# A change to a kernel

A Trainium2 kernel in raw Bass. Each change is traced through the code before it is run; then its result is given, and at the end why.

## The inputs

From the reference program:

~~~python
kernel_name = 'mk_conv_seq_d2_conv_nchw1024_r4_e644af'
~~~

The reference program's inputs, by name, type and shape:

~~~text
x: float32 [4, 256, 16, 16]
L0_conv_w1: float32 [64, 256, 1, 1]
L0_conv_gn1_scale: float32 [64]
L0_conv_gn1_bias: float32 [64]
L0_conv_w_off: float32 [27, 64, 3, 3]
L0_conv_b_off: float32 [27]
L0_conv_w2: float32 [64, 64, 3, 3]
L0_conv_gn2_scale: float32 [64]
L0_conv_gn2_bias: float32 [64]
L0_conv_w3: float32 [256, 64, 1, 1]
L0_conv_gn3_scale: float32 [256]
L0_conv_gn3_bias: float32 [256]
L1_conv_w1: float32 [64, 256, 1, 1]
L1_conv_peg_w: float32 [64, 1, 3, 3]
L1_conv_peg_b: float32 [64]
L1_conv_w2: float32 [64, 64, 3, 3]
L1_conv_w3: float32 [256, 64, 1, 1]
L1_conv_bn1_g: float32 [64]
L1_conv_bn1_b: float32 [64]
L1_conv_bn1_m: float32 [64]
L1_conv_bn1_v: float32 [64]
L1_conv_bn2_g: float32 [64]
L1_conv_bn2_b: float32 [64]
L1_conv_bn2_m: float32 [64]
L1_conv_bn2_v: float32 [64]
L1_conv_bn3_g: float32 [256]
L1_conv_bn3_b: float32 [256]
L1_conv_bn3_m: float32 [256]
L1_conv_bn3_v: float32 [256]
~~~

## The kernel

This version passes the check below. Parts that the changes do not touch are left out, as marked.

~~~python
from contextlib import ExitStack
import concourse.bass as bass
from concourse import mybir
P = 128
B, C, H, W = 4, 256, 16, 16
HALVES = 2
B2 = B // HALVES
N = H * W
CB = 64
TAPS = 9
OFF = 3 * TAPS
OFF_ROWS = 32
CH = C // P
PIX = B2 * N
NQ = N // P
T = B2 * NQ
ROWS_Q = H // NQ
PER_SLOT = 3
SLOT_OF = (1, 2, 0)
TURNS = TAPS // PER_SLOT
TAPS_A = 5
BANK = 512
V_MAIN = BANK // CB
UNITS = T * HALVES
ROOT_AT, NORMALISE_AT = 20, 22
WHOLE = UNITS - HALVES
THIRDS = tuple((i, j) for i in range(WHOLE) for j in range(TURNS)) + tuple(
    (WHOLE + h, j) for j in range(TURNS) for h in range(HALVES))
def third_after(t, k):
    return THIRDS.index((HALVES * t + 1, k // PER_SLOT)) + 1
def products_before(i, j):
    return i + 1 if i < WHOLE else WHOLE + HALVES * j + i - WHOLE + 1
HP, WP = H + 2, W + 2
EPS = 1e-5
QMAX = float(2 ** 15 - 1)
LEAST_MAX = 1e-12
ROUND = 1.5 * 2.0 ** 23
SQRT2 = 1.4142135623730951
LEAST_POWER = 2.0 ** -14
# ... lines 40 to 44 left out
ALU = mybir.AluOpType
ACT = mybir.ActivationFunctionType
AX_X = mybir.AxisListType.X
(V_GN1S, V_GN1B, V_GN2S, V_GN2B, V_GN3S, V_GN3B, V_PEGB, V_BOFF, V_BNG, V_BNB, V_BNM, V_BNV) = (
    0, 1, 2, 3, 4, 8, 12, 13, 14, 18, 22, 26)
V_COLS = 30
Q_W1, Q_PEG, Q_W2, Q_W3 = 0, CH * CB, CH * CB + TAPS, CH * CB + TAPS + TAPS * CB
Q_COLS = Q_W3 + C
C_FOLD, C_COORD, C_ID, C_AVG8, C_DEV8 = 0, CB, CB + H, CB + H + P, CB + H + 2 * P
C_COLS = C_DEV8 + P
PIECES = ((0, 0, 0, 2), (0, 1, 0, 2), (1, 0, 0, 2), (1, 1, 0, 2))
IDLE = (7, 2, 3, 4, 8, 5, 1, 7, 7, 5, 0, 6, 0, 6, 0, 2, 0, 3)
def build(nc, x, first, pairs, consts, woff, grid, w2, w3, wq, out):
    with ExitStack() as ctx:
        def sb(name, shape, dt=F32):
            return ctx.enter_context(nc.sbuf_tensor(name, shape, dt))
        def ps(name, shape):
            return ctx.enter_context(nc.psum_tensor(name, shape, F32))
        def sem(name):
            return ctx.enter_context(nc.semaphore(name))
# ... lines 65 to 67 left out
        vec = first_sb[:, CH * CB:CH * CB + V_COLS]
# ... lines 69 to 78 left out
        w2_sb = sb("w2_sb", [P, TAPS * CB])
# ... lines 80 to 86 left out
        feat_flat = sb("feat_flat", [P, PIX])
        om_sb = sb("om_sb", [P, PIX])
        omt_sb = sb("omt_sb", [P, B2, NQ, HALVES, OFF_ROWS])
# ... lines 90 to 96 left out
        SIZE = CH * PIX * HALVES
        def pieces(t):
            return t.rearrange("p (c b h n) -> p c b h n", c=CH, b=B2, h=HALVES)
# ... lines 100 to 119 left out
        bn_std = sb("bn_std", [P, 4])
        bn_inv = sb("bn_inv", [P, 4])
        bn_off = sb("bn_off", [P, 4])
# ... lines 123 to 131 left out
        bn_minus = sb("bn_minus", [P, 2])
        bn_mul = sb("bn_mul", [P, 4])
        slot = [ps(f"slot{i}", [P, 2 * BANK]) for i in range(3)]
        acc = [ps(f"acc{b2}", [P, BANK]) for b2 in range(B2)]
        small = [slot[2][:, BANK * b2:BANK * b2 + BANK] for b2 in range(B2)]
        first_in, pairs_in, consts_in, woff_in, grid_in, w2_in, w3_in, wq_in, stored = (
            sem(n) for n in ("first_in", "pairs_in", "consts_in", "woff_in", "grid_in", "w2_in", "w3_in", "wq_in", "stored"))
# ... lines 139 to 142 left out
        bn_std_ready = sem("bn_std_ready")
# ... lines 144 to 150 left out
        gn_ready = sem("gn_ready")
        feat_ready = sem("feat_ready")
        flat_ready = sem("flat_ready")
        om_done = sem("om_done")
        om_ready = sem("om_ready")
        om_rest_ready = sem("om_rest_ready")
        omt_done = sem("omt_done")
        omt_ready = sem("omt_ready")
        mask_ready = sem("mask_ready")
        diff_ready = sem("diff_ready")
# ... lines 161 to 163 left out
        hats_ready = sem("hats_ready")
        v_done = sem("v_done")
        v_ready = sem("v_ready")
        g_ready = sem("g_ready")
        turned = sem("turned")
# ... lines 169 to 181 left out
        lo_ready = sem("lo_ready")
        hi_ready = sem("hi_ready")
        qconv_done = sem("qconv_done")
        raw_ready = sem("raw_ready")
        act_ready = sem("act_ready")
        sum_ready = sem("sum_ready")
        half_ready = sem("half_ready")
        res_ready = sem("res_ready")
        chain = sem("dve_chain")
        block = ctx.enter_context(nc.Block())
        def window(tile, b2, k):
            dy, dx = k // 3, k % 3
            return tile[:, b2, dy:dy + H, dx:dx + W]
        def inner(tile, b2):
            return tile[:, b2, 1:1 + H, 1:1 + W]
        def image(t):
            return t.rearrange("p (y x) -> p y x", y=H)
        def conv3_out(c, h, b2):
            if b2 == 1 and c == 0:
                return acc[h][:, 0:N]
            bank = c * (1 - b2)
            return slot[h][:, BANK * bank:BANK * bank + N]
        def vars_of(b2):
            return acc[0][:, 0:4] if b2 == 0 else slot[1][:, BANK:BANK + 4]
        def sums_of(n, b2):
            return acc[0][:, N:N + 8] if n == 3 else small[b2][:, 0:8]
        spread = [small[0][:, P + P * b2:2 * P + P * b2] for b2 in range(B2)]
        def rows(h):
            return slice(CB * h, CB * h + CB)
        def flat(t):
            return t.rearrange("p h n -> p (h n)")
        x_v = x.rearrange("(h b) (c p) n -> b c p h n", h=HALVES, c=CH)
        out_v = out.rearrange("(h b) (c p) n -> b c p h n", h=HALVES, c=CH)
        @block.sync
        def _(sp):
# ... lines 217 to 222 left out
            sp.dma_start(grid_sb[:], grid).then_inc(grid_in, 16)
            sp.dma_start(consts_sb[:], consts).then_inc(consts_in, 16)
            sp.dma_start(w2_sb[:], w2).then_inc(w2_in, 16)
            sp.dma_start(wq_sb[:], wq).then_inc(wq_in, 16)
            sp.dma_start(w3_sb[:], w3).then_inc(w3_in, 16)
# ... lines 228 to 234 left out
        def _(pool):
            nc.gpsimd.memset(feat[:], 0.0).then_inc(pads_zero, 1)
            for t in pads:
                nc.gpsimd.memset(t[:], 0.0).then_inc(pads_zero, 1)
            for b2 in range(B2):
                pool.wait_ge(feat_ready, b2 + 1)
                nc.gpsimd.tensor_copy(image(feat_flat[:, N * b2:N * b2 + N]), inner(feat, b2)).then_inc(flat_ready, 1)
            pool.wait_ge(wq_ready, 1)
            nc.gpsimd.tensor_tensor(
                pegq[:], fold.unsqueeze(1).to_broadcast([P, TAPS, CB]),
                wqb[:, Q_PEG:Q_PEG + TAPS].unsqueeze(2).to_broadcast([P, TAPS, CB]), ALU.mult).then_inc(placed, 1)
        @block.tensor
        def _(pe):
            def idle(n, bank):
                for _ in range(n):
                    nc.tensor.matmul(bank, zeros[:, 0:P], zeros[:], start=True, stop=True)
            spare = slot[1][:, BANK:2 * BANK]
            pe.wait_ge(zeros_ready, 1)
            idle(IDLE[0], spare)
            def conv1(b2):
                for c in range(CH):
                    pe.wait_ge(x_in[b2][c], 16)
                    for h in range(HALVES):
                        mm = nc.tensor.matmul(acc[b2][rows(h), 0:N], w1_sb[:, c, :], x_sb[:, c, b2, h, :],
                                              start=(c == 0), stop=(c == CH - 1))
                mm.then_inc(conv1_done, 1)
            def pair_sums(n, b2):
                pe.wait_ge(mv_ready, n)
                nc.tensor.matmul(sums_of(n, b2)[:, 0:2], avg2, mv[:, b2, 0, :], start=True, stop=True)
                nc.tensor.matmul(sums_of(n, b2)[:, 4:5], dev2, mv[:, b2, 0, 0:1], start=True, stop=True
                                 ).then_inc(sums_done, 1)
            pe.wait_ge(first_in, 16)
            conv1(0)
            idle(IDLE[1], spare)
            pe.wait_ge(pairs_in, 16)
            pair_sums(1, 0)
            conv1(1)
            idle(IDLE[2], spare)
            pair_sums(2, 1)
            def om_step(b2, s):
                for p in range(2):
                    k = s + TAPS_A * p
                    if k < TAPS:
                        mm = nc.tensor.matmul(slot[0][CB * p:CB * p + CB, BANK * b2:BANK * b2 + N],
                                              woff_sb[:, k, :], window(feat, b2, k), start=(s == 0),
                                              stop=(k in (TAPS_A - 1, TAPS - 1)))
                return mm
            def om_turn(b2):
                pe.wait_ge(om_ready, b2 + 1)
                pe.wait_ge(om_rest_ready, b2 + 1)
                for q in range(NQ):
                    at = N * b2 + P * q
                    mm = nc.tensor.matmul(slot[1][:, BANK * b2 + CB * q:BANK * b2 + CB * q + CB],
                                          om_sb[:, at:at + P], fold, start=True, stop=True)
                mm.then_inc(omt_done, 1)
            pe.wait_ge(woff_in, 16)
            for b2 in range(B2):
                pe.wait_ge(feat_ready, b2 + 1)
                for s in range(TAPS_A):
                    mm = om_step(b2, s)
                    if b2 == 1 and s == 1:
                        pe.wait_ge(consts_in, 16)
                        om_turn(0)
                mm.then_inc(om_done, 1)
            v_banks = [small[0], small[1], acc[0][:], acc[1][:]]
            pe.wait_ge(w2_in, 16)
            def make_v(i):
                b2, q, h = i // 4, i // 2 % 2, i % 2
                pe.wait_ge(flat_ready, b2 + 1)
                if i >= 4:
                    pe.wait_ge(v_ready, i - 3)
                at = N * b2 + P * q
                lhs = feat_flat[rows(h), at:at + P]
                nc.tensor.matmul(v_banks[i % 4], lhs, w2_sb[rows(h), 0:BANK], start=True, stop=True
                                 ).then_inc(v_done, 1)
            def make_last_v(i):
                b2, q, h = i // 4, i // 2 % 2, i % 2
                at = BANK * h + CB * (i // 2)
                return nc.tensor.matmul(slot[0][:, at:at + CB], feat_flat[rows(h), N * b2 + P * q:N * b2 + P * q + P],
                                        w2_sb[rows(h), BANK:TAPS * CB], start=True, stop=True)
            for i in range(4):
                make_v(i)
            om_turn(1)
            for i in range(4):
                make_last_v(i)
            for i in range(4, 2 * T):
                make_v(i)
                mm = make_last_v(i)
            mm.then_inc(v_done, 1)
            def turn(n):
                i, j = THIRDS[n]
                pe.wait_ge(g_ready, products_before(i, j))
                if n < TURNS:
                    pe.wait_ge(v_ready, (5, 6, 2 * T + 1)[n])
                else:
                    pe.wait_ge(g_copied, n - TURNS + 1)
                for k in range(PER_SLOT * j, PER_SLOT * j + PER_SLOT):
                    for q in range(NQ):
                        at = CB * (NQ * (k - PER_SLOT * j) + q)
                        for r in range(HALVES):
                            mm = nc.tensor.transpose(
                                slot[SLOT_OF[n % TURNS]][:, BANK * r + at:BANK * r + at + CB],
                                g_rows[i % 3][rows(r), k, ROWS_Q * q:ROWS_Q * q + ROWS_Q, :],
                                ident[rows(r), CB * r:CB * r + CB])
                mm.then_inc(turned, 1)
            def sample(t, first_tap, last_tap):
                b2, at = t // NQ, P * (t % NQ)
                for k in range(first_tap, last_tap + 1):
                    pe.wait_ge(g_copied, third_after(t, k))
                    for q in range(NQ):
                        for h in range(HALVES):
                            mm = nc.tensor.matmul(
                                acc[b2][rows(h), at:at + P], v_sb[:, B2 * h + b2, q, k, :],
                                g_cols[t][h][:, NQ * k + q, :],
                                start=(k == 0 and q == 0), stop=(k == TAPS - 1 and q == NQ - 1))
                return mm
            def turns(first, last):
                for n in range(first, last + 1):
                    turn(n)
            turns(0, 5)
            sample(0, 0, 4)
            turns(6, 8)
            sample(0, 5, 6)
            turns(9, 11)
            sample(0, 7, 8)
            sample(1, 0, 3)
            turns(12, 14)
            sample(1, 4, 6)
            turns(15, 17)
            sample(1, 7, 8).then_inc(sampled, 1)
            sample(2, 0, 3)
            turns(18, 20)
            pair_sums(3, 0)
            sample(2, 4, 6)
            turns(21, 23)
            sample(2, 7, 8)
            sample(3, 0, 1)
            def conv3(b2):
                pe.wait_ge(feat2_ready, b2 + 1)
                for c in range(CH):
                    if b2 == 1 and c == 1:
                        pe.wait_ge(norm3_ready, 2)
                    for h in range(HALVES):
                        mm = nc.tensor.matmul(conv3_out(c, h, b2), w3_sb[rows(h), h, P * c:P * c + P],
                                              feat2[rows(h), b2, :], start=True, stop=True)
                    mm.then_inc(conv3_done, 1)
            def eight_means(b2):
                pe.wait_ge(mv_ready, 4 + 2 * b2)
                nc.tensor.matmul(small[b2][:, 8:12], avg8, mv[:, b2, :, 0], start=True, stop=True)
                nc.tensor.matmul(small[b2][:, 12:16], dev8, mv[:, b2, :, 0], start=True, stop=True
                                 ).then_inc(sums_done, 1)
                nc.tensor.matmul(vars_of(b2), avg8, mv[:, b2, :, 1], start=True, stop=False,
                                 skip_group_check=True)
            def eight_vars(b2):
                pe.wait_ge(sq_ready, b2 + 1)
                nc.tensor.matmul(vars_of(b2), avg8, dev_sb[:, b2, :], start=False, stop=True,
                                 skip_group_check=True
                                 ).then_inc(sq_done, 1)
            def spread_max(n, b2):
                biased = n >= 3
                if biased:
                    pe.wait_ge(raw_ready, B2 * (n - 3) + b2 + 1)
                else:
                    pe.wait_ge(max_ready, B2 * (n - 1) + b2 + 1)
                nc.tensor.matmul(spread[b2] if biased else small[b2][:, P:2 * P],
                                 mx[:, n, b2:b2 + 1].to_broadcast([P, P]), ident, start=not biased, stop=True, is_transpose=not biased,
                                 skip_group_check=True).then_inc(max_spread, 1)
            def spread_bias(n):
                pe.wait_ge(quot_ready, CH * B2 + B2 * (n - 3) + 1)
                nc.tensor.matmul(small[0][:, P:P + B2 * P].rearrange("p (b n) -> p b n", b=B2),
                                 bn_off[:, n - 3:n - 2].to_broadcast([P, P]),
                                 ident.unsqueeze(1).to_broadcast([P, B2, P]),
                                 start=True, stop=False, skip_group_check=True)
# ... lines 408 to 428 left out
            for b2 in range(B2):
                for part, ready in ((n1_lo, lo_ready), (n1_hi, hi_ready)):
                    if part is n1_hi or b2 == 1:
                        idle(IDLE[14 + (part is n1_hi) + 2 * b2 - 1], spare)
                    for c in range(CH):
                        pe.wait_ge(ready, CH * b2 + c + 1)
                        for h in range(HALVES):
                            mm = nc.tensor.matmul(acc[b2][rows(h), 0:N], wqb[:, Q_W1 + CB * c:Q_W1 + CB * c + CB],
                                                  part[:, c, b2, h, :], start=(part is n1_lo and c == 0),
                                                  stop=(part is n1_hi and c == CH - 1))
                mm.then_inc(qconv_done, 1)
                if b2 == 1:
                    spread_max(2, 0)
# ... lines 442 to 444 left out
            def parts_ready(n, b2):
                pe.wait_ge(lo_ready, CH * B2 + HALVES * (B2 * (n - 2) + b2 + 1))
                pe.wait_ge(hi_ready, CH * B2 + HALVES * (B2 * (n - 2) + b2 + 1))
            def window_conv(weights, pad, n):
                spread_bias(n + 1)
                for b2 in range(B2):
                    parts_ready(n, b2)
                    for k in range(TAPS):
                        for h in range(HALVES):
                            mm = nc.tensor.matmul(acc[b2][rows(h), 0:N], weights(k), window(pad[:, b2], h, k),
                                                  start=(k == 0), stop=(k == TAPS - 1))
                    mm.then_inc(qconv_done, 1)
                spread_max(n + 1, 0)
                idle(IDLE[10 + 2 * (n - 2)], spare)
# ... lines 459 to 463 left out
            for c in range(CH):
                for b2 in range(B2):
                    parts_ready(4, b2)
                    nc.tensor.matmul(slot[c][:, BANK * b2:BANK * b2 + BANK], wqb[:, Q_W3 + P * c:Q_W3 + P * c + P],
                                     flat(n4[:, b2]), start=True, stop=True).then_inc(qconv_done, 1)
        @block.scalar
        def _(a):
            a.dma_start(x_sb[:, 0, 0], x_v[0, 0]).then_inc(x_in[0][0], 16)
            nc.scalar.preload_act_table(ACT.Sqrt)
            a.wait_ge(bn_var_ready, 1)
            nc.scalar.activation(bn_std[:], bn_std[:], ACT.Sqrt).then_inc(bn_std_ready, 1)
            def root(done, b2):
                a.wait_ge(var_ready, done)
                nc.scalar.activation(std[:, b2, 0:1], var[:, b2, 0:1], ACT.Sqrt, bias=eps_sb[:, 0:1]
                                     ).then_inc(std_ready, 1)
            def normalise(done, b2, dst, src, ready):
                a.wait_ge(gn_ready, 2 * done)
                nc.scalar.activation(dst, src, ACT.Relu, bias=gn_bias[:, b2, 0:1], scale=gn_scale[:, b2, 0:1]
                                     ).then_inc(ready, 1)
            root(1, 0)
            a.wait_ge(pads_zero, 1)
            normalise(1, 0, inner(feat, 0), image(acc[0][:, 0:N]), feat_ready)
            root(2, 1)
            normalise(2, 1, inner(feat, 1), image(acc[1][:, 0:N]), feat_ready)
            def copy_om_rest(b2):
                a.wait_ge(om_done, b2 + 1)
                nc.scalar.activation(om_sb[CB:P, N * b2:N * b2 + N], slot[0][CB:P, BANK * b2:BANK * b2 + N],
                                     ACT.Copy).then_inc(om_rest_ready, 1)
            def make_mask(b2):
                a.wait_ge(omt_ready, b2 + 1)
                nc.scalar.activation(mask[:, b2], omt_sb[:, b2, :, :, 2 * TAPS:OFF], ACT.Sigmoid
                                     ).then_inc(mask_ready, 1)
            def copy_omt(b2):
                a.wait_ge(omt_done, b2 + 1)
                nc.scalar.activation(omt_sb[:, b2].rearrange("p q h o -> p (q h o)"),
                                     slot[1][:, BANK * b2:BANK * b2 + NQ * CB], ACT.Copy).then_inc(omt_ready, 1)
                make_mask(b2)
            def distance(t):
                a.wait_ge(diff_ready, t - 1)
                v = hats[:, t].rearrange("p h a k y -> p (h a k y)")
                nc.scalar.activation(v, v, ACT.Abs).then_inc(abs_ready, 1)
                a.wait_ge(abs_ready, t - 1)
                nc.scalar.activation(v, v, ACT.Relu, bias=one_sb[:, 0:1], scale=-1.0).then_inc(relu1_ready, 1)
            v_banks = [small[0], small[1], acc[0][:], acc[1][:]]
            def copy_v(i):
                b2, q, h = i // 4, i // 2 % 2, i % 2
                a.wait_ge(v_done, i + 1)
                nc.scalar.activation(v_sb[:, B2 * h + b2, q, 0:V_MAIN, :].rearrange("p k o -> p (k o)"),
                                     v_banks[i % 4], ACT.Copy).then_inc(v_ready, 1)
            copy_om_rest(0)
            nc.scalar.preload_act_table(ACT.Sigmoid)
            make_mask(0)
            copy_om_rest(1)
            for i in range(2 * T):
                copy_v(i)
                if i == 3:
                    copy_omt(1)
            a.wait_ge(v_done, 2 * T + 1)
            for h in range(HALVES):
                last = nc.scalar.activation(v_sb[:, B2 * h:B2 * h + B2, :, V_MAIN, :],
                                            slot[0][:, BANK * h:BANK * h + T * CB].rearrange(
                                                "p (b q o) -> p b q o", b=B2, q=NQ), ACT.Copy)
            last.then_inc(v_ready, 1)
            def copy_g(n):
                i, j = THIRDS[n]
                per = PER_SLOT * NQ
                a.wait_ge(turned, n + 1)
                src = slot[SLOT_OF[n % TURNS]][:].rearrange("p (r n) -> p r n", r=HALVES)[:, :, 0:per * CB]
                dst = g_cols[i // HALVES][i % HALVES][:, per * j:per * j + per, :]
                nc.scalar.activation(dst.rearrange("p k (r n) -> p k r n", r=HALVES),
                                     src.rearrange("p r (k n) -> p k r n", k=per), ACT.Copy).then_inc(g_copied, 1)
            for n in range(len(THIRDS)):
                copy_g(n)
                if n == 8:
                    distance(2)
                if n == 11:
                    distance(3)
                    nc.scalar.preload_act_table(ACT.Sqrt)
                if n == 14:
                    a.wait_ge(wq_in, 16)
                    nc.scalar.activation(wq_sign[:], wq_sb[:], ACT.Sign).then_inc(sign_ready, 1)
                if n == ROOT_AT:
                    root(3, 0)
                if n == NORMALISE_AT:
                    normalise(3, 0, feat2[:, 0, :], acc[0][:, 0:N], feat2_ready)
            def norm3(b2, pieces3=(0, 1, 2)):
                a.wait_ge(gn_ready, 2 * (4 + 2 * b2))
                for i in pieces3:
                    c, h = i // HALVES, i % HALVES
                    nc.scalar.activation(y0[:, c, b2, h, :], conv3_out(c, h, b2),
                                         ACT.Identity, bias=gn_bias[:, b2, i:i + 1], scale=gn_scale[:, b2, i:i + 1]
                                         ).then_inc(norm3_ready, 1)
            def relu0(b2):
                a.wait_ge(sum_ready, 4 * b2 + 4)
                nc.scalar.activation(flat(y0[:, 0, b2]), flat(y0[:, 0, b2]), ACT.Relu).then_inc(relu_ready, 1)
            def root4(b2):
                a.wait_ge(sums_done, 4 + 2 * b2)
                nc.scalar.activation(dev_sb[:, b2, :], small[b2][:, 12:16], ACT.Square).then_inc(sq_ready, 1)
                a.wait_ge(sq_done, b2 + 1)
                nc.scalar.activation(std[:, b2, :], vars_of(b2), ACT.Sqrt, bias=eps_sb[:, 0:1]
                                     ).then_inc(std_ready, 1)
            root4(0)
            root(4, 1)
            norm3(0, (0,))
            normalise(5, 1, feat2[:, 1, :], acc[1][:, 0:N], feat2_ready)
            norm3(0, (1, 2))
            relu0(0)
# ... lines 571 to 573 left out
            def high_part(dst, src, done):
                a.wait_ge(quot_ready, done)
                nc.scalar.activation(dst, src, ACT.Copy, scale=256.0).then_inc(hi_ready, 1)
            def byte(t, n, dt):
                return t.bitcast(dt).rearrange("p (n e) -> p n e", e=4)[:, :, n]
            for b2 in range(B2):
                for c in range(CH):
                    high_part(flat(n1_hi[:, c, b2]), byte(flat(quot[:, c, b2]), 1, I8), CH * b2 + c + 1)
            q2 = quot[:, 0, 0].rearrange("p b n -> p (b n)")
            def high_parts(n, dst):
                for b2 in range(B2):
                    for h in range(HALVES):
                        src = byte(q2[rows(h), N * b2:N * b2 + N], 1, I8)
                        high_part(dst(b2, h), image(src) if n < 4 else src, CH * B2 + B2 * (n - 2) + b2 + 1)
# ... lines 588 to 595 left out
            for i, (c, b2, h, n) in enumerate(PIECES):
# ... lines 597 to 599 left out
                piece = flat(res[:, c, b2, h:h + n])
                nc.scalar.activation(piece, piece, ACT.Relu, bias=bn_off[:, 2 + c:3 + c]).then_inc(res_ready, 1)
        @block.vector
        def _(dve):
            count = [0]
            def settle(ins):
                count[0] += 1
                ins.then_inc(chain, 1)
                dve.wait_ge(chain, count[0])
            def before_next(ins):
                count[0] += 1
                ins.then_inc(chain, 1)
            tt, ts, stt = nc.vector.tensor_tensor, nc.vector.tensor_scalar, nc.vector.scalar_tensor_tensor
            nc.vector.memset(zeros[:], 0.0).then_inc(zeros_ready, 1)
            nc.vector.memset(eps_sb[:], EPS)
            nc.vector.memset(zero_sb[:], 0.0)
            nc.vector.memset(least_scale[:], LEAST_MAX / QMAX)
            nc.vector.memset(one_sb[:], 1.0)
            dve.wait_ge(first_in, 16)
            ts(bn_std[:], vec[:, V_BNV:V_BNV + 4], EPS, None, ALU.add).then_inc(bn_var_ready, 1)
            def moments(b2):
                settle(nc.vector.bn_stats(stats[:, b2, 0, :], acc[b2][:, 0:N]))
                nc.vector.bn_aggr(mv[:, b2, 0, :], stats[:, b2, 0, :]).then_inc(mv_ready, 1)
            def pair_var(done, b2):
                dve.wait_ge(sums_done, done)
                sums = sums_of(done, b2)
                ts(var[:, b2, 0:1], sums[:, 4:5], sums[:, 4:5], sums[:, 1:2], ALU.mult, ALU.add
                   ).then_inc(var_ready, 1)
            def pair_scale(done, b2, gamma, beta):
                before_next(tt(mean_gamma[:, b2, 0:1], sums_of(done, b2)[:, 0:1], vec[:, gamma:gamma + 1], ALU.mult))
                dve.wait_ge(std_ready, done)
                settle(nc.vector.reciprocal(rstd[:, b2, 0:1], std[:, b2, 0:1]))
                tt(gn_scale[:, b2, 0:1], rstd[:, b2, 0:1], vec[:, gamma:gamma + 1], ALU.mult).then_inc(gn_ready, 1)
                stt(gn_bias[:, b2, 0:1], mean_gamma[:, b2, 0:1], rstd[:, b2, 0:1], vec[:, beta:beta + 1], ALU.mult,
                    ALU.subtract, reverse1=True).then_inc(gn_ready, 1)
            dve.wait_ge(conv1_done, 1)
            moments(0)
            pair_var(1, 0)
            pair_scale(1, 0, V_GN1S, V_GN1B)
            dve.wait_ge(conv1_done, 2)
            moments(1)
            pair_var(2, 1)
            pair_scale(2, 1, V_GN1S, V_GN1B)
            def add_grid(b2):
                dve.wait_ge(om_done, b2 + 1)
                stt(om_sb[0:CB, N * b2:N * b2 + N], slot[0][0:CB, BANK * b2:BANK * b2 + N],
                    vec[0:CB, V_BOFF:V_BOFF + 1], grid_sb[:, N * b2:N * b2 + N], ALU.add, ALU.add
                    ).then_inc(om_ready, 1)
            def differences(t):
                dve.wait_ge(omt_ready, t // NQ + 1)
                return tt(hats[:, t].rearrange("p h a k y -> p h (a k) y"),
                          omt_sb[:, t // NQ, t % NQ, :, 0:2 * TAPS].unsqueeze(3).to_broadcast(
                              [P, HALVES, 2 * TAPS, H]),
                          coord.unsqueeze(1).unsqueeze(1).to_broadcast([P, HALVES, 2 * TAPS, H]), ALU.subtract)
            def make_hats(t):
                v = hats[:, t].rearrange("p h a k y -> p (h a k y)")
                settle(ts(v.bitcast(I32), v.bitcast(I32), 0x7FFFFFFF, None, ALU.bitwise_and))
                ts(v, v, 1.0, 1.0, ALU.min, ALU.subtract).then_inc(hats_made, 1)
            def apply_mask(t):
                if t < NQ:
                    dve.wait_ge(hats_made, t + 1)
                else:
                    dve.wait_ge(relu1_ready, t - 1)
                dve.wait_ge(mask_ready, t // NQ + 1)
                tt(hats[:, t, :, 1], hats[:, t, :, 1],
                   mask[:, t // NQ, t % NQ].unsqueeze(3).to_broadcast([P, HALVES, TAPS, H]), ALU.mult
                   ).then_inc(hats_ready, 1)
            def make_g(i, first_tap=0, last_tap=TAPS - 1):
                t, h = i // HALVES, i % HALVES
                taps = slice(first_tap, last_tap + 1)
                shape = [P, last_tap + 1 - first_tap, H, W]
                dve.wait_ge(hats_ready, t + 1)
                if i >= 3:
                    dve.wait_ge(turned, TURNS * (i - 2))
                tt(g_rows[i % 3][:, taps], hats[:, t, h, 1, taps].unsqueeze(3).to_broadcast(shape),
                   hats[:, t, h, 0, taps].unsqueeze(2).to_broadcast(shape), ALU.mult).then_inc(g_ready, 1)
            dve.wait_ge(grid_in, 16)
            dve.wait_ge(consts_in, 16)
            add_grid(0)
            dve.wait_ge(bn_std_ready, 1)
            settle(nc.vector.reciprocal(bn_std[:], bn_std[:]))
            settle(tt(bn_inv[:], bn_std[:], vec[:, V_BNG:V_BNG + 4], ALU.mult))
            settle(tt(bn_off[:], bn_inv[:], vec[:, V_BNM:V_BNM + 4], ALU.mult))
            settle(tt(bn_off[:], vec[:, V_BNB:V_BNB + 4], bn_off[:], ALU.subtract))
            settle(stt(bn_off[:, 0:1], bn_inv[:, 0:1], vec[:, V_PEGB:V_PEGB + 1], bn_off[:, 0:1], ALU.mult, ALU.add))
            settle(ts(bn_minus[:], bn_off[:, 0:2], -1.0, None, ALU.mult))
            dve.wait_ge(omt_done, 1)
            nc.vector.tensor_copy(omt_sb[:, 0].rearrange("p q h o -> p (q h o)"), slot[1][:, 0:NQ * CB]
                                  ).then_inc(omt_ready, 1)
            settle(differences(0))
            make_hats(0)
            add_grid(1)
            apply_mask(0)
            make_g(0)
            make_g(1)
            settle(differences(1))
            make_hats(1)
            apply_mask(1)
            make_g(2)
            differences(2).then_inc(diff_ready, 1)
            make_g(3)
            differences(3).then_inc(diff_ready, 1)
            apply_mask(2)
            make_g(4)
            make_g(5)
            apply_mask(3)
            def make_third(j, h):
                make_g(WHOLE + h, PER_SLOT * j, PER_SLOT * j + PER_SLOT - 1)
            make_third(0, 0)
            make_third(0, 1)
            make_third(1, 0)
            make_third(1, 1)
            dve.wait_ge(sampled, 1)
            moments(0)
            make_third(2, 0)
            pair_var(3, 0)
            make_third(2, 1)
            pair_scale(3, 0, V_GN2S, V_GN2B)
            dve.wait_ge(wq_in, 16)
            settle(ts(wq_mag[:].bitcast(I32), wq_sb[:].bitcast(I32), 0x7FFFFFFF, None, ALU.bitwise_and))
            settle(ts(wq_mag[:], wq_mag[:], SQRT2, 1e-20 * SQRT2, ALU.mult, ALU.add))
            settle(ts(wq_mag[:].bitcast(I32), wq_mag[:].bitcast(I32), 0x7F800000, None, ALU.bitwise_and))
            settle(ts(wq_mag[:], wq_mag[:], LEAST_POWER, 1.0, ALU.max, ALU.min))
            dve.wait_ge(sign_ready, 1)
            tt(wqb[:], wq_mag[:], wq_sign[:], ALU.mult).then_inc(wq_ready, 1)
            def eight_moments(b2):
                for c in range(CH):
                    dve.wait_ge(conv3_done, CH * b2 + c + 1)
                    for h in range(HALVES):
                        last = nc.vector.bn_stats(stats[:, b2, HALVES * c + h, :],
                                                  conv3_out(c, h, b2))
                    settle(last)
                    for i in range(HALVES * c, HALVES * c + HALVES):
                        last = nc.vector.bn_aggr(mv[:, b2, i, :], stats[:, b2, i, :])
                last.then_inc(mv_ready, 1)
            def eight_scale(b2):
                dve.wait_ge(sq_ready, b2 + 1)
                before_next(tt(mean_gamma[:, b2, :], small[b2][:, 8:12], vec[:, V_GN3S:V_GN3S + CH * HALVES],
                               ALU.mult))
                dve.wait_ge(std_ready, 4 + 2 * b2)
                settle(nc.vector.reciprocal(rstd[:, b2, :], std[:, b2, :]))
                tt(gn_scale[:, b2, :], rstd[:, b2, :], vec[:, V_GN3S:V_GN3S + CH * HALVES], ALU.mult
                   ).then_inc(gn_ready, 1)
                settle(tt(dev_sb[:, b2, :], rstd[:, b2, :], mean_gamma[:, b2, :], ALU.mult))
                tt(gn_bias[:, b2, :], vec[:, V_GN3B:V_GN3B + CH * HALVES], dev_sb[:, b2, :], ALU.subtract
                   ).then_inc(gn_ready, 1)
            def norm3(b2):
                dve.wait_ge(gn_ready, 2 * (4 + 2 * b2))
                ts(y0[:, 1, b2, 1, :], conv3_out(1, 1, b2), gn_scale[:, b2, 3:4],
                   gn_bias[:, b2, 3:4], ALU.mult, ALU.add).then_inc(half_read, 1)
            def add_residual(b2, order):
                for i, normed in order:
                    c, h = i // HALVES, i % HALVES
                    if normed:
                        dve.wait_ge(norm3_ready, 3 * b2 + normed)
                    else:
                        dve.wait_ge(half_read, b2 + 1)
                    last = nc.vector.tensor_tensor_reduce(y0[:, c, b2, h, :], y0[:, c, b2, h, :], x_sb[:, c, b2, h, :],
                                                          1.0, 0.0, ALU.add, ALU.max, piece_max[:, b2, i:i + 1])
                    last.then_inc(sum_ready, 1)
            def largest(b2):
                dve.wait_ge(sum_ready, 4 * b2 + 4)
                nc.vector.tensor_reduce(mx[:, 1, b2:b2 + 1], piece_max[:, b2, :], AX_X, ALU.max
                                        ).then_inc(max_ready, 1)
                return ts(flat(y0[:, 1, b2]), flat(y0[:, 1, b2]), 0.0, None, ALU.max)
            def first_half_max(n, floor):
                dve.wait_ge(max_spread, B2 * (n - 1) + 1)
                settle(nc.vector.tensor_reduce(first_max[:, n:n + 1], small[0][:, P:2 * P], AX_X, ALU.max))
                settle(ts(first_scale[:, n:n + 1], first_max[:, n:n + 1], floor, 1.0 / QMAX, ALU.max, ALU.mult))
            def make_scale_of_both(n):
                dve.wait_ge(max_spread, B2 * n)
                settle(nc.vector.tensor_tensor_reduce(unused[:], small[0][:, P:P + B2 * P],
                                                      zero_sb[:].to_broadcast([P, B2 * P]), 1.0 / QMAX,
                                                      least_scale[:, 0:1], ALU.add, ALU.max,
                                                      q_scale[:, n:n + 1]))
                settle(nc.vector.reciprocal(q_inv[:, n:n + 1], q_scale[:, n:n + 1]))
            def make_scale(n):
                dve.wait_ge(max_spread, B2 * (n - 1) + 2)
                settle(nc.vector.tensor_tensor_reduce(unused[:, 0:P], small[1][:, P:2 * P],
                                                      zero_sb[:].to_broadcast([P, P]), 1.0 / QMAX,
                                                      first_scale[:, n:n + 1], ALU.add, ALU.max,
                                                      q_scale[:, n:n + 1]))
                settle(nc.vector.reciprocal(q_inv[:, n:n + 1], q_scale[:, n:n + 1]))
# ... lines 783 to 800 left out
            def quotient(n, dst, src):
                ts(dst, src, q_inv[:, n:n + 1], ROUND, ALU.mult, ALU.add).then_inc(quot_ready, 1)
            def byte(t, n, dt):
                return t.bitcast(dt).rearrange("p (n e) -> p n e", e=4)[:, :, n]
            def low_part(dst, src, done):
                dve.wait_ge(quot_ready, done)
                nc.vector.tensor_copy(dst, src).then_inc(lo_ready, 1)
            def low1(i):
                b2, c = i // CH, i % CH
                low_part(flat(n1_lo[:, c, b2]), byte(flat(quot[:, c, b2]), 0, U8), i + 1)
# ... lines 811 to 823 left out
                def quotients(b2):
                    if n > 2:
                        dve.wait_ge(act_ready, B2 * (n - 3) + b2 + 1)
                    quotient(n, q2[:, N * b2:N * b2 + N], srcs[b2])
                def low_parts(b2):
                    for h in range(HALVES):
                        low = byte(q2[rows(h), N * b2:N * b2 + N], 0, U8)
                        low_part(dst(b2, h), image(low) if n < 4 else low, CH * B2 + B2 * (n - 2) + b2 + 1)
# ... lines 832 to 840 left out
            for b2 in range(B2):
                dve.wait_ge(qconv_done, b2 + 1)
                nc.vector.tensor_reduce(mx[:, 2, b2:b2 + 1], acc[b2][:, 0:N], AX_X, ALU.max,
                                        apply_absolute_value=True).then_inc(max_ready, 1)
                if b2 == 0:
                    settle(ts(q_floor[:], q_inv[:, 1:2], LEAST_MAX, None, ALU.mult))
# ... lines 847 to 867 left out
            for i, (c, b2, h, n) in enumerate(PIECES):
                dve.wait_ge(qconv_done, 3 * B2 + B2 * c + b2 + 1)
                at = BANK * b2 + N * h
                stt(flat(res[:, c, b2, h:h + n]), slot[c][:, at:at + N * n], bn_mul[:, 2 + c:3 + c],
                    flat(y0[:, c, b2, h:h + n]), ALU.mult, ALU.add).then_inc(sum_ready, 1)
            dve.wait_ge(sum_ready, 4 * B2 + len(PIECES))
            ts(res[:, c, b2, 1, :], res[:, c, b2, 1, :], bn_off[:, 2 + c:3 + c], 0.0, ALU.add, ALU.max
               ).then_inc(half_ready, 1)
def kernel(**inputs):
# ... lines 877 to 883 left out
    vec = first[:, CH * CB:]
    def both(col, v):
        vec[:CB, col] = v
        vec[CB:, col] = v
# ... lines 888 to 933 left out
    args = [nc.dram_tensor(k, v.shape, F32, kind="ExternalInput").ap() for k, v in arrays.items()]
    out = nc.dram_tensor("out", (B, C, N), F32, kind="ExternalOutput").ap()
# ... lines 936 to 939 left out
~~~

## The check

Each version is built for the chip and then run in the instruction-level simulator with its race detector on. The run must end, and the outputs must be finite and agree with the reference within bounds. A version can fail by a data race, a semaphore race, a deadlock, NaN or inf, wrong values, a read of memory that it has not written, or a refusal by the build. The simulator fills memory that was never written with NaN and refuses most reads of bytes that still belong to an earlier tile.

## Change 1, to the kernel above

~~~diff
--- before.py
+++ after.py
@@ -194,6 +194,13 @@
             return tile[:, b2, dy:dy + H, dx:dx + W]
         def inner(tile, b2):
             return tile[:, b2, 1:1 + H, 1:1 + W]
+        def om_of(b2, p):
+            return (slot[0] if b2 == 0 else acc[1])[rows(p), 0:N]
+        def omt_of(b2):
+            return (slot[1] if b2 == 0 else acc[1])[:, 0:NQ * CB]
+        v_banks = (small[0], small[1], acc[0][:], acc[1][:], acc[0][:], acc[0][:], acc[0][:], acc[1][:])
+        def last_v_of(h):
+            return slot[h][:, 0:T * CB]
         def image(t):
             return t.rearrange("p (y x) -> p y x", y=H)
         def conv3_out(c, h, b2):
@@ -275,7 +282,7 @@
                 for p in range(2):
                     k = s + TAPS_A * p
                     if k < TAPS:
-                        mm = nc.tensor.matmul(slot[0][CB * p:CB * p + CB, BANK * b2:BANK * b2 + N],
+                        mm = nc.tensor.matmul(om_of(b2, p),
                                               woff_sb[:, k, :], window(feat, b2, k), start=(s == 0),
                                               stop=(k in (TAPS_A - 1, TAPS - 1)))
                 return mm
@@ -284,48 +291,55 @@
                 pe.wait_ge(om_rest_ready, b2 + 1)
                 for q in range(NQ):
                     at = N * b2 + P * q
-                    mm = nc.tensor.matmul(slot[1][:, BANK * b2 + CB * q:BANK * b2 + CB * q + CB],
+                    mm = nc.tensor.matmul(omt_of(b2)[:, CB * q:CB * q + CB],
                                           om_sb[:, at:at + P], fold, start=True, stop=True)
                 mm.then_inc(omt_done, 1)
             pe.wait_ge(woff_in, 16)
-            for b2 in range(B2):
-                pe.wait_ge(feat_ready, b2 + 1)
-                for s in range(TAPS_A):
-                    mm = om_step(b2, s)
-                    if b2 == 1 and s == 1:
-                        pe.wait_ge(consts_in, 16)
-                        om_turn(0)
-                mm.then_inc(om_done, 1)
-            v_banks = [small[0], small[1], acc[0][:], acc[1][:]]
             pe.wait_ge(w2_in, 16)
             def make_v(i):
                 b2, q, h = i // 4, i // 2 % 2, i % 2
                 pe.wait_ge(flat_ready, b2 + 1)
-                if i >= 4:
-                    pe.wait_ge(v_ready, i - 3)
                 at = N * b2 + P * q
                 lhs = feat_flat[rows(h), at:at + P]
-                nc.tensor.matmul(v_banks[i % 4], lhs, w2_sb[rows(h), 0:BANK], start=True, stop=True
+                nc.tensor.matmul(v_banks[i], lhs, w2_sb[rows(h), 0:BANK], start=True, stop=True
                                  ).then_inc(v_done, 1)
             def make_last_v(i):
                 b2, q, h = i // 4, i // 2 % 2, i % 2
-                at = BANK * h + CB * (i // 2)
-                return nc.tensor.matmul(slot[0][:, at:at + CB], feat_flat[rows(h), N * b2 + P * q:N * b2 + P * q + P],
+                at = CB * (i // 2)
+                return nc.tensor.matmul(last_v_of(h)[:, at:at + CB], feat_flat[rows(h), N * b2 + P * q:N * b2 + P * q + P],
                                         w2_sb[rows(h), BANK:TAPS * CB], start=True, stop=True)
-            for i in range(4):
-                make_v(i)
-            om_turn(1)
-            for i in range(4):
-                make_last_v(i)
-            for i in range(4, 2 * T):
-                make_v(i)
+            pe.wait_ge(feat_ready, 1)
+            for s in range(TAPS_A):
+                mm = om_step(0, s)
+            mm.then_inc(om_done, 1)
+            make_v(0)
+            pe.wait_ge(consts_in, 16)
+            om_turn(0)
+            make_v(1)
+            make_v(2)
+            pe.wait_ge(feat_ready, 2)
+            make_v(3)
+            pe.wait_ge(omt_ready, 1)
+            pe.wait_ge(flat_ready, B2)
+            for i in range(2 * T):
                 mm = make_last_v(i)
             mm.then_inc(v_done, 1)
+            pe.wait_ge(v_ready, 3)
+            make_v(4)
+            pe.wait_ge(v_ready, 4)
+            for s in range(TAPS_A):
+                mm = om_step(1, s)
+                if s == 2:
+                    pe.wait_ge(v_ready, 6)
+                    make_v(5)
+            mm.then_inc(om_done, 1)
+            pe.wait_ge(v_ready, 7)
+            make_v(6)
             def turn(n):
                 i, j = THIRDS[n]
                 pe.wait_ge(g_ready, products_before(i, j))
                 if n < TURNS:
-                    pe.wait_ge(v_ready, (5, 6, 2 * T + 1)[n])
+                    pe.wait_ge(v_ready, 5)
                 else:
                     pe.wait_ge(g_copied, n - TURNS + 1)
                 for k in range(PER_SLOT * j, PER_SLOT * j + PER_SLOT):
@@ -353,8 +367,11 @@
                     turn(n)
             turns(0, 5)
             sample(0, 0, 4)
+            om_turn(1)
             turns(6, 8)
             sample(0, 5, 6)
+            pe.wait_ge(omt_ready, 2)
+            make_v(7)
             turns(9, 11)
             sample(0, 7, 8)
             sample(1, 0, 3)
@@ -487,7 +504,7 @@
             normalise(2, 1, inner(feat, 1), image(acc[1][:, 0:N]), feat_ready)
             def copy_om_rest(b2):
                 a.wait_ge(om_done, b2 + 1)
-                nc.scalar.activation(om_sb[CB:P, N * b2:N * b2 + N], slot[0][CB:P, BANK * b2:BANK * b2 + N],
+                nc.scalar.activation(om_sb[CB:P, N * b2:N * b2 + N], om_of(b2, 1),
                                      ACT.Copy).then_inc(om_rest_ready, 1)
             def make_mask(b2):
                 a.wait_ge(omt_ready, b2 + 1)
@@ -496,7 +513,7 @@
             def copy_omt(b2):
                 a.wait_ge(omt_done, b2 + 1)
                 nc.scalar.activation(omt_sb[:, b2].rearrange("p q h o -> p (q h o)"),
-                                     slot[1][:, BANK * b2:BANK * b2 + NQ * CB], ACT.Copy).then_inc(omt_ready, 1)
+                                     omt_of(b2), ACT.Copy).then_inc(omt_ready, 1)
                 make_mask(b2)
             def distance(t):
                 a.wait_ge(diff_ready, t - 1)
@@ -504,26 +521,24 @@
                 nc.scalar.activation(v, v, ACT.Abs).then_inc(abs_ready, 1)
                 a.wait_ge(abs_ready, t - 1)
                 nc.scalar.activation(v, v, ACT.Relu, bias=one_sb[:, 0:1], scale=-1.0).then_inc(relu1_ready, 1)
-            v_banks = [small[0], small[1], acc[0][:], acc[1][:]]
             def copy_v(i):
                 b2, q, h = i // 4, i // 2 % 2, i % 2
-                a.wait_ge(v_done, i + 1)
+                a.wait_ge(v_done, i + 1 + (i >= 4))
                 nc.scalar.activation(v_sb[:, B2 * h + b2, q, 0:V_MAIN, :].rearrange("p k o -> p (k o)"),
-                                     v_banks[i % 4], ACT.Copy).then_inc(v_ready, 1)
+                                     v_banks[i], ACT.Copy).then_inc(v_ready, 1)
             copy_om_rest(0)
             nc.scalar.preload_act_table(ACT.Sigmoid)
             make_mask(0)
-            copy_om_rest(1)
-            for i in range(2 * T):
+            for i in range(4):
                 copy_v(i)
-                if i == 3:
-                    copy_omt(1)
-            a.wait_ge(v_done, 2 * T + 1)
+            a.wait_ge(v_done, 5)
             for h in range(HALVES):
                 last = nc.scalar.activation(v_sb[:, B2 * h:B2 * h + B2, :, V_MAIN, :],
-                                            slot[0][:, BANK * h:BANK * h + T * CB].rearrange(
-                                                "p (b q o) -> p b q o", b=B2, q=NQ), ACT.Copy)
+                                            last_v_of(h).rearrange("p (b q o) -> p b q o", b=B2, q=NQ), ACT.Copy)
             last.then_inc(v_ready, 1)
+            for i in range(4, 7):
+                copy_v(i)
+            copy_om_rest(1)
             def copy_g(n):
                 i, j = THIRDS[n]
                 per = PER_SLOT * NQ
@@ -534,7 +549,10 @@
                                      src.rearrange("p r (k n) -> p k r n", k=per), ACT.Copy).then_inc(g_copied, 1)
             for n in range(len(THIRDS)):
                 copy_g(n)
+                if n == 5:
+                    copy_omt(1)
                 if n == 8:
+                    copy_v(7)
                     distance(2)
                 if n == 11:
                     distance(3)
@@ -642,7 +660,7 @@
             pair_scale(2, 1, V_GN1S, V_GN1B)
             def add_grid(b2):
                 dve.wait_ge(om_done, b2 + 1)
-                stt(om_sb[0:CB, N * b2:N * b2 + N], slot[0][0:CB, BANK * b2:BANK * b2 + N],
+                stt(om_sb[0:CB, N * b2:N * b2 + N], om_of(b2, 0),
                     vec[0:CB, V_BOFF:V_BOFF + 1], grid_sb[:, N * b2:N * b2 + N], ALU.add, ALU.add
                     ).then_inc(om_ready, 1)
             def differences(t):
@@ -676,22 +694,15 @@
             dve.wait_ge(grid_in, 16)
             dve.wait_ge(consts_in, 16)
             add_grid(0)
-            dve.wait_ge(bn_std_ready, 1)
-            settle(nc.vector.reciprocal(bn_std[:], bn_std[:]))
-            settle(tt(bn_inv[:], bn_std[:], vec[:, V_BNG:V_BNG + 4], ALU.mult))
-            settle(tt(bn_off[:], bn_inv[:], vec[:, V_BNM:V_BNM + 4], ALU.mult))
-            settle(tt(bn_off[:], vec[:, V_BNB:V_BNB + 4], bn_off[:], ALU.subtract))
-            settle(stt(bn_off[:, 0:1], bn_inv[:, 0:1], vec[:, V_PEGB:V_PEGB + 1], bn_off[:, 0:1], ALU.mult, ALU.add))
-            settle(ts(bn_minus[:], bn_off[:, 0:2], -1.0, None, ALU.mult))
             dve.wait_ge(omt_done, 1)
-            nc.vector.tensor_copy(omt_sb[:, 0].rearrange("p q h o -> p (q h o)"), slot[1][:, 0:NQ * CB]
+            nc.vector.tensor_copy(omt_sb[:, 0].rearrange("p q h o -> p (q h o)"), omt_of(0)
                                   ).then_inc(omt_ready, 1)
             settle(differences(0))
             make_hats(0)
-            add_grid(1)
             apply_mask(0)
             make_g(0)
             make_g(1)
+            add_grid(1)
             settle(differences(1))
             make_hats(1)
             apply_mask(1)
@@ -715,6 +726,13 @@
             pair_var(3, 0)
             make_third(2, 1)
             pair_scale(3, 0, V_GN2S, V_GN2B)
+            dve.wait_ge(bn_std_ready, 1)
+            settle(nc.vector.reciprocal(bn_std[:], bn_std[:]))
+            settle(tt(bn_inv[:], bn_std[:], vec[:, V_BNG:V_BNG + 4], ALU.mult))
+            settle(tt(bn_off[:], bn_inv[:], vec[:, V_BNM:V_BNM + 4], ALU.mult))
+            settle(tt(bn_off[:], vec[:, V_BNB:V_BNB + 4], bn_off[:], ALU.subtract))
+            settle(stt(bn_off[:, 0:1], bn_inv[:, 0:1], vec[:, V_PEGB:V_PEGB + 1], bn_off[:, 0:1], ALU.mult, ALU.add))
+            settle(ts(bn_minus[:], bn_off[:, 0:2], -1.0, None, ALU.mult))
             dve.wait_ge(wq_in, 16)
             settle(ts(wq_mag[:].bitcast(I32), wq_sb[:].bitcast(I32), 0x7FFFFFFF, None, ALU.bitwise_and))
             settle(ts(wq_mag[:], wq_mag[:], SQRT2, 1e-20 * SQRT2, ALU.mult, ALU.add))
~~~

### Trace

1. The diff, in order.
- Helpers: `om_of` puts image 0 in slot[0] bank 0 and image 1 in acc[1]; `omt_of` uses slot[1] bank 0 and acc[1]. `v_banks` becomes eight entries: small0, small1, acc0, acc1, acc0, acc0, acc0, acc1. `last_v_of(h)` is slot[h][:, 0:256].
- PE `om_step` and `om_turn` use the helpers. `make_v` loses its own `v_ready` wait. The schedule is rewritten: all `make_last_v` calls come after `make_v(3)`, then `make_v(4)`, om of image 1, `make_v(5)` and `make_v(6)`.
- `turn` n<3 waits `v_ready` 5. `om_turn(1)` moves before turns(6,8), and `make_v(7)` moves before turns(9,11).
- ACT: new `copy_v` thresholds; last-tap copies after `copy_v(3)`; `copy_om_rest(1)` after `copy_v(6)`; `copy_omt(1)` at n=5; `copy_v(7)` at n=8.
- DVE: `add_grid(1)` moves after `make_g(1)`. The `bn_std`…`bn_minus` block moves after `pair_scale(3, ...)`.

2. Names and shapes. `om_of` calls `rows`, which is defined later in `build`, but the call happens only inside the blocks, after that definition. `v_banks` uses `small` and `acc`, both already bound. `omt_of` gives [128,128], matching q·h·o = 2·2·32. `last_v_of` gives 256 columns, matching b·q·o = 2·2·64. Column `CB * (i // 2)` runs 0, 64, 128, 192 for i = 0..7, and i//2 = 2·b2+q, the order the copy unpacks. Every matmul output stays within one 2 KiB bank, and PSUM readers are ACT and DVE only.

3. First writes over old PSUM contents.
- `make_v(0)` writes small[0]. Its earlier readers are `pair_var(1,0)` and `mean_gamma`; `feat_ready` 1 follows `gn_ready` 2, which follows the `settle` in `pair_scale`. Ordered.
- `make_v(1)` writes small[1], read by `pair_scale(2,1)`. It comes after `om_turn(0)`, which waits `om_ready` 1; `add_grid(0)` is behind `pair_scale(2,1)` on DVE, and the chain wait there already covers the `mean_gamma` read.
- `make_v(2)` writes acc[0] after `feat_ready` 1, so `normalise(1,0)` and `moments(0)` are done. `make_v(3)` writes acc[1] after `pe.wait_ge(feat_ready, 2)`.

4. Do the last-tap products overwrite om data still being read? slot[0] bank 0 is read by `add_grid(0)` and `copy_om_rest(0)`; `om_turn(0)` waited for `om_ready` and `om_rest_ready` at 1. slot[1] bank 0 is read by the DVE `tensor_copy`; `pe.wait_ge(omt_ready, 1)` covers it. Could another increment meet that wait? The other incrementer, `copy_omt(1)`, needs `omt_done` 2, much later. `flat_ready` 2 covers feat_flat. Row halves h=0 and h=1 go to different banks, which avoids the collision between row tiles that the Trainium skill's PSUM page describes.

5. Semaphore values. `v_done`: `make_v(0..3)` give 1..4, the final last-tap matmul 5, then `make_v(4..7)` give 6, 7, 8, 9. `copy_v` waits `i + 1 + (i >= 4)`: 1..4 and 6, 7, 8, 9; the last-tap copy waits 5. `v_ready`: 1..4, then 5, then copies 4, 5, 6 give 6, 7, 8, and copy 7 gives 9. The counts agree on both sides.

6. acc[0] reuse. `make_v(4)` waits `v_ready` 3 (copy 2 done); `make_v(5)` waits 6 (copy 4 done); `make_v(6)` waits 7 (copy 5 done). Is `sample(0,...)` held until copy 6 has read acc[0]? PE has no wait on `v_ready` 8. `sample` waits `g_copied` at `third_after(0,0)` = index of (1,0) + 1 = 4. `copy_g(3)` stands after `copy_v(6)` on ACT, and the Trainium skill's PSUM page states that ACT is strict FIFO, with increments attached to completion. The later increment therefore covers the earlier read.

7. acc[1] reuse. `om_step(1, ...)` waits `v_ready` 4, so copy 3 is done. `make_v(5)` falls between accumulation steps s=2 and s=3, but its `start=True` targets acc[0]. The PSUM page limits the clear to the output's own bank, so the om sums survive. Two groups p=0 and p=1 share acc[1] in separate quadrants, rows 0–63 and 64–127.
`om_turn(1)` overwrites acc[1] only after `om_ready` 2 and `om_rest_ready` 2. `make_v(7)` overwrites it after `omt_ready` 2. `sample(2,0,3)` waits `g_copied` 16, that is `copy_g(15)`; `copy_v(7)` is issued at n=8, ahead of it on ACT. No unordered access remains in this bank.

8. Slots used by turns. n=0 takes slot[1]: bank 0 held last-tap data, bank 1 only PE idle output. n=1 takes slot[2], read by copies 0 and 1. n=2 takes slot[0]. All are released by `v_ready` 5, the increment on the second last-tap copy. That value also covers v_sb for b2=0 with all nine taps. Entries for b2=1 are first read by `sample(2,...)`, after `g_copied` 16, behind all of copies 4..7. Written before read.

9. Can the new order lock? ACT: `make_mask(0)` needs `omt_ready` 1 from DVE, which needs PE `om_turn(0)`; that needs `om_ready` 1 and `om_rest_ready` 1, both earlier. Copies 0..3 need `make_v(0..3)`, with no wait on ACT copies. The last-tap copy needs 5, and copy 4 needs `make_v(4)` after `v_ready` 3. `copy_om_rest(1)` needs `om_done` 2, issued after `make_v(5)`; copies 4 to 6 precede it, and none of their producers waits on it. `v_ready` 7 for `make_v(6)` comes from copy 5, also ahead.
DVE: `add_grid(1)` waits `om_done` 2 after `make_g(0)` and `make_g(1)`; PE reaches that without any `g_ready`. No cycle so far.

10. Middle trip. PE turns(0,5) need `g_ready` 1 and 2, both before `add_grid(1)`. `om_turn(1)` then needs only items already on their way. ACT at n=5 waits `omt_done` 2, which PE issues before turn(6), and `sample(0,0,4)` before it needs `g_copied` 5 at most, given by n=4. PE waits `omt_ready` 2 after turns(6,8), which need `g_ready` 3 from `make_g(2)`, ahead of `differences(2)` on DVE. At n=8 ACT waits `v_done` 9; `make_v(7)` precedes turn(9). DVE `differences(2)` waits `omt_ready` 2, then `distance(2)` gets `diff_ready` 1. Turn(9) needs `make_g(3)`, with `turned` 3 long met. Everything drains.

11. `make_mask(1)` now runs at n=5, before the Sqrt preload at n=11, under the Sigmoid table. `apply_mask(2)` waits `mask_ready` 2. Satisfied.

12. Moved bn block. It carries its `bn_std_ready` wait, and its settles count from `count[0]` at issue. The printed reader `spread_bias` waits `quot_ready` of at least 5, and the printed quotients lie later on DVE; `bn_off` in the final Relu is later still. Lines 408 to 428, 783 to 800 and 847 to 867 are left out.

13. Weighing. No fault was found. The riskiest access is `sample(0,0,4)` writing acc[0] over `make_v(6)`, and likewise `sample(2,...)` over `make_v(7)`, with no direct `v_ready` wait; `pe.wait_ge(g_copied, third_after(t, k))` closes both through ACT's in-order completion. The forecast is that the version passes.

Verdict before the run: it passes the check (chance of passing: 90 in 100).

### Result

The version passed the check. It also gave the right result on a Trainium2 chip.

## Why change 1 passed

A near version failed with a data race:

~~~text
RaceCondition: Single-core race (core 0)
READ(feat_flat) without proper synchronization with prior op WRITE(feat_flat) which is Pool instruction #9, but this READ is only synchronized with Pool instructions through #8.
Prior Instruction I-81 :  PL TensorCopy wait:S[feat_ready]>=2 out=[dt.float32@feat_flat_set+256:[[512, 128], [1, 256]]] in=[dt.float32@feat_set+343:[[648, 128], [18, 16], [1, 16]]]  update:S[flat_ready]++1
[cut]
~~~

From that version to this one:

~~~diff
--- before.py
+++ after.py
@@ -321,4 +321,5 @@
             make_v(3)
             pe.wait_ge(omt_ready, 1)
+            pe.wait_ge(flat_ready, B2)
             for i in range(2 * T):
                 mm = make_last_v(i)
~~~

The easiest place to break was the last-tap loop. `make_last_v(i)` has no wait of its own. For i = 4..7, `b2` is 1, so it reads `feat_flat` columns 256 to 511, which Pool's second `tensor_copy` writes.

Before the change, the i = 4..7 calls each followed `make_v(i)`, whose `pe.wait_ge(flat_ready, b2 + 1)` asked for 2. Now all eight calls precede `make_v(4)`, and `make_v(0)` to `make_v(3)` ask only for 1. `pe.wait_ge(feat_ready, 2)` does not help: it is the condition under which that Pool copy starts, not its completion. The added `pe.wait_ge(flat_ready, B2)` asks for 2, and the second copy carries the second increment.

The near version lacks exactly that line. Its message names the write `feat_flat_set+256`, 256 columns wide, with `wait:S[feat_ready]>=2`: the second copy, Pool #9, while the reader is synchronized only through #8. The reader's instruction is not printed; it is likely `make_last_v(4)`, the first call to read that half.

The deciding rule comes from the message and the code: a read must be ordered after the completion of the write. The printed waits also order the reused banks, including `acc[0]` and `acc[1]`.

The trace in hindsight. Step 4 decided it: "`flat_ready` 2 covers feat_flat" closes the very access that the near version raced on, though in few words and without noting that `make_last_v` lost its earlier cover from `make_v`. Step 13 named a different riskiest access, `sample(0,0,4)` over `make_v(6)`.

Recounted: `third_after(0,0)` is 4, `third_after(2,0)` is 16, `v_done` reaches 9, and `v_ready` 6 and 7 are copies 4 and 5.

Step 6 infers that a later ACT increment covers an earlier read from strict FIFO; the result settles that for the checker. Step 12 rests partly on left-out lines for the readers of the moved `bn_inv` and `bn_minus`; the result settles that doubt for this version too.

To carry over. When calls that read a buffer are moved ahead of the calls whose semaphore waits used to cover them, check for each half of the buffer that a wait on its writer's completion still precedes the first read; a wait on that writer's input does not serve.
